# A change to a kernel

A Trainium2 kernel in raw Bass. Each change is traced through the code before it is run; then its result is given, and at the end why.

## The inputs

The reference program's inputs, by name, type and shape:

~~~text
x: float32 [128, 64, 128]
ctx_1024: float32 [128, 64, 128]
mask_1x1xSxS2_ik0: int32 [1, 1, 64, 64]
L0_attn_Wq: float32 [128, 128]
L0_attn_Wk: float32 [128, 128]
L0_attn_Wv: float32 [128, 128]
L0_attn_Wo: float32 [128, 128]
L0_xattn_Wq: float32 [128, 128]
L0_xattn_bq: float32 [128]
L0_xattn_Wk: float32 [128, 128]
L0_xattn_bk: float32 [128]
L0_xattn_Wv: float32 [128, 128]
L0_xattn_bv: float32 [128]
L0_xattn_Wo: float32 [128, 128]
L0_xattn_bo: float32 [128]
L0_ffn_gate_W: float32 [8, 128]
L0_ffn_gate_b: float32 [8]
L0_ffn_wi_W: float32 [512, 128]
L0_ffn_wi_b: float32 [512]
L0_ffn_wo_W: float32 [128, 512]
L0_ffn_wo_b: float32 [128]
L0_ffn_lora_A: float32 [8, 4, 128]
L0_ffn_lora_B: float32 [8, 512, 4]
L1_attn_Wq: float32 [128, 128]
L1_attn_bq: float32 [128]
L1_attn_Wk: float32 [128, 32]
L1_attn_bk: float32 [32]
L1_attn_Wv: float32 [128, 32]
L1_attn_bv: float32 [32]
L1_attn_Wc: float32 [32, 64]
L1_attn_We: float32 [64, 32]
L1_attn_Wo: float32 [128, 128]
L1_attn_bo: float32 [128]
L1_attn_gamma: float32 [128]
L1_attn_beta: float32 [128]
L1_xattn_Wq: float32 [128, 128]
L1_xattn_Wkv: float32 [256, 128]
L1_xattn_Wout: float32 [128, 128]
L1_xattn_lna_g: float32 [128]
L1_xattn_lna_b: float32 [128]
L1_xattn_lnb_g: float32 [8]
L1_xattn_lnb_b: float32 [8]
L1_xattn_Wqh: float32 [8, 8]
L1_xattn_bqh: float32 [8]
L1_xattn_Wkh: float32 [8, 8]
L1_xattn_bkh: float32 [8]
L1_xattn_Wvh: float32 [8, 8]
L1_xattn_bvh: float32 [8]
L1_xattn_theta: float32 []
L1_xattn_threshold: float32 []
L1_xattn_factor: float32 []
L1_xattn_temp: float32 []
L1_ffn_cn_w1: float32 [128, 128]
L1_ffn_cn_b1: float32 [128]
L1_ffn_cn_w2: float32 [128, 64]
L1_ffn_cn_b2: float32 [64]
L1_ffn_cn_w3: float32 [64, 32]
L1_ffn_cn_b3: float32 [32]
L1_ffn_cn_w4: float32 [32, 1]
L1_ffn_cn_b4: float32 [1]
L1_ffn_gc_w1: float32 [128, 64]
L1_ffn_gc_b1: float32 [64]
L1_ffn_gc_w2: float32 [64, 32]
L1_ffn_gc_b2: float32 [32]
L1_ffn_gc_w3: float32 [32, 1]
L1_ffn_gc_b3: float32 [1]
L1_ffn_adaptive_range: float32 [1]
L2_attn_m1_in_w: float32 [512, 128]
L2_attn_m1_conv_w: float32 [256, 4]
L2_attn_m1_conv_b: float32 [256]
L2_attn_m1_xproj_w: float32 [40, 256]
L2_attn_m1_dt_w: float32 [256, 8]
L2_attn_m1_dt_b: float32 [256]
L2_attn_m1_Alog: float32 [256, 16]
L2_attn_m1_D: float32 [256]
L2_attn_m1_out_w: float32 [128, 256]
L2_attn_m2_in_w: float32 [512, 128]
L2_attn_m2_conv_w: float32 [256, 4]
L2_attn_m2_conv_b: float32 [256]
L2_attn_m2_xproj_w: float32 [40, 256]
L2_attn_m2_dt_w: float32 [256, 8]
L2_attn_m2_dt_b: float32 [256]
L2_attn_m2_Alog: float32 [256, 16]
L2_attn_m2_D: float32 [256]
L2_attn_m2_out_w: float32 [128, 256]
L2_attn_norm_g: float32 [128]
L2_attn_norm_b: float32 [128]
L2_attn_ffn_g: float32 [128]
L2_attn_ffn_b: float32 [128]
L2_attn_ff1_w: float32 [512, 128]
L2_attn_ff1_b: float32 [512]
L2_attn_ff2_w: float32 [128, 512]
L2_attn_ff2_b: float32 [128]
L2_xattn_Wq: float32 [128, 512]
L2_xattn_Wk: float32 [128, 512]
L2_xattn_Wv: float32 [128, 512]
L2_xattn_Wo: float32 [512, 128]
L2_xattn_bo: float32 [128]
L2_ffn_w_router: float32 [128]
L2_ffn_W_qkv: float32 [384, 128]
L2_ffn_W_out: float32 [128, 128]
L2_ffn_g1: float32 [128]
L2_ffn_g2: float32 [128]
L2_ffn_W1: float32 [341, 128]
L2_ffn_W2: float32 [341, 128]
L2_ffn_W3: float32 [128, 341]
L3_attn_W_qkv: float32 [128, 4096]
L3_attn_W_out: float32 [2048, 128]
L3_xattn_wq_w: float32 [128, 128]
L3_xattn_wq_b: float32 [128]
L3_xattn_wk_w: float32 [128, 128]
L3_xattn_wk_b: float32 [128]
L3_xattn_wv_w: float32 [128, 128]
L3_xattn_wv_b: float32 [128]
L3_xattn_out_w: float32 [128, 128]
L3_xattn_out_b: float32 [128]
L3_ffn_router_w: float32 [128, 8]
L3_ffn_w1: float32 [8, 128, 256]
L3_ffn_w2: float32 [8, 256, 128]
~~~

## The kernel

This version passes the check below. Parts that the changes do not touch are left out, as marked.

~~~python
import math
from contextlib import ExitStack
import numpy as np
import concourse.bass as bass
from concourse import mybir
from concourse.alu_op_type import AluOpType as ALU
F32 = mybir.dt.float32
BF16 = mybir.dt.bfloat16
I32 = mybir.dt.int32
ACT = mybir.ActivationFunctionType
AX = mybir.AxisListType.X
P = 128
D = 128
S = 64
TPG = 4
GT = TPG * P
SPG = GT // S
BIG = 1e30
class Core:
    def __init__(self, nc, ctx, groups):
        def sb(name, shape, dt=F32):
            return ctx.enter_context(nc.sbuf_tensor(name, shape, dt))
        self.nc, self.NG, self.NT = nc, groups, groups * TPG
        pad = self.NT + 2 * TPG
        self.X = sb("X", [P, pad, D])
        self.Y = sb("Y", [P, pad, D])
        self.MV = sb("MV", [P, pad, 2])
        self.RS = sb("RS", [P, pad])
        self.NM = sb("NM", [P, pad])
# ... lines 30 to 32 left out
        self.ident = sb("ident", [P, P])
        self.ones = sb("ones", [P, P])
# ... lines 35 to 42 left out
    def sb(self, name, shape, dt=F32):
        return self.ctx.enter_context(self.nc.sbuf_tensor(f"{self.name}_{name}", shape, dt))
    def ps(self, name, shape):
        return self.ctx.enter_context(self.nc.psum_tensor(f"{self.name}_{name}", shape, F32))
    def sem(self, name):
        self.sems.append(self.nc.alloc_semaphore(name=f"{self.name}_{name}"))
        return self.sems[-1]
def bc(ap, shape):
    return ap.to_broadcast(shape)
# ... lines 52 to 55 left out
        steps = C.NT // ROW_TILES
        loaded, zeroed = sc.sem("loaded"), sc.sem("zeroed")
        x_loaded = [sc.sem(f"x_loaded{n}") for n in range(steps)]
        st = sc.sb("st", [P, ROW_TILES, 6])
        mv = sc.sb("mv", [P, ROW_TILES, 2])
        block = ctx.enter_context(nc.Block())
        @block.sync
        def _(sp):
            for n in range(steps):
                tiles = slice(n * ROW_TILES, (n + 1) * ROW_TILES)
                sp.dma_start(C.X[:, tiles, :], x.rearrange("(n p) d -> p n d", p=P)[:, tiles, :]).then_inc(x_loaded[n], 16)
            sp.dma_start(C.ident[:], constants["ident"]).then_inc(loaded, 16)
        @block.gpsimd
        def _(pool):
            nc.gpsimd.memset(C.Y[:], 0.0).then_inc(zeroed, 1)
            nc.gpsimd.memset(C.ones[:], 1.0).then_inc(zeroed, 1)
            nc.gpsimd.memset(C.X[:, C.NT:, :], 0.0).then_inc(zeroed, 1)
            nc.gpsimd.memset(C.MV[:, C.NT:, :], 0.0).then_inc(zeroed, 1)
        @block.vector
        def _(dve):
            for n in range(steps):
                dve.wait_ge(x_loaded[n], 16)
                row_stats(nc, dve, C, C.X, st, mv, n, ROW_TILES)
                dve.drain()
            dve.wait_ge(loaded, 16)
ROW_TILES = 16
# ... lines 82 to 90 left out
    def __init__(self, C, sc, eps, second=None):
        self.C, self.eps, self.second = C, eps, second
        self.shifted, self.rooted = sc.sem("shifted_var"), sc.sem("rooted_var")
    def dve(self, dve):
        C, nc = self.C, self.C.nc
        mean, var = C.MV[:, :, 0], C.MV[:, :, 1]
# ... lines 97 to 120 left out
        self.C, self.eps, self.mean_square = C, eps, mean_square
        self.shifted, self.rooted = sc.sem("shifted_var"), sc.sem("rooted_var")
    def dve(self, dve):
        C, nc = self.C, self.C.nc
        mean, var = C.MV[:, :, 0], C.MV[:, :, 1]
# ... lines 126 to 142 left out
NH, HD = 16, 8
NB = NH // 2
RG, HR = 4, 4
# ... lines 146 to 148 left out
def attn16_table(C, name, mode, W, kT_dram=None):
# ... lines 150 to 152 left out
    UC = UT * P
# ... lines 154 to 157 left out
        sb, ps, sem = sc.sb, sc.ps, sc.sem
# ... lines 159 to 175 left out
        xn, xnT = sb("xn", [P, UT, D]), sb("xnT", [P, 2, UC])
# ... lines 177 to 183 left out
        st, mv = sb("st", [P, UT, 6]), sb("mv", [P, TPG, 2])
        ps_s, ps_t = ps("ps_s", [P, RG, UT * HR * S]), ps("ps_t", [P, 2, 4 * P])
        ps_a, ps_b = ps("ps_a", [P, 512]), ps("ps_b", [P, 512])
# ... lines 187 to 191 left out
        seqs = lambda a: a.rearrange("p (s k) -> p s k", k=S)
        loaded, prepared = sem("loaded"), sem("prepared")
        kv_loaded = [sem("kv_loaded0"), sem("kv_loaded1")]
        xn_ready, xT_done, xT_ready = sem("xn_ready"), sem("xT_done"), sem("xT_ready")
# ... lines 196 to 204 left out
        out_done, out_read, scaled, begun = sem("out_done"), sem("out_read"), sem("scaled"), sem("begun")
        scales = NormScales(C, sc, 1e-5, 1e-6 if rank else None)
        block = ctx.enter_context(nc.Block())
        loads = [(wq, W["wq"]), (wo, W["wo"]), (wk, W["wk"]), (wv, W["wv"]), (hmask, W["hmask"])]
# ... lines 209 to 598 left out
            def normalise(w):
                dve.wait_ge(pv_done, w + 1)
                nc.vector.reciprocal(rden[:], o_acc[:, :, :, HD])
                dve.drain()
                tt(on[:].rearrange("p t (h e) -> p t h e", e=HD), o_acc[:, :, :, 0:HD],
                   bc(rden[:].unsqueeze(3), [P, UT, NH, HD]), ALU.mult).then_inc(on_ready, 1)
# ... lines 605 to 693 left out
def attn16_linear(C, name, W):
    nc = C.nc
    UC = UT * P
# ... lines 697 to 701 left out
        sb, ps, sem = sc.sb, sc.ps, sc.sem
# ... lines 703 to 706 left out
        both, bv32w = sb("both", [32, D]), sb("bv32w", [32, P])
        wk, wv, bk, bv = sb("wk", [P, D]), sb("wv", [P, D]), sb("bk", [P, 1]), sb("bv", [P, D])
        xn, xnT = sb("xn", [P, 2, UT, D]), sb("xnT", [P, 2, UC])
# ... lines 710 to 714 left out
        st, mv = sb("st", [P, UT, 6]), sb("mv", [P, TPG, 2])
        ps_s, ps_a, ps_b = ps("ps_s", [P, RG, 512]), ps("ps_a", [P, 2, UC]), ps("ps_b", [P, 512])
        ps_c, ps_t = ps("ps_c", [P, 512]), ps("ps_t", [P, 512])
# ... lines 718 to 720 left out
        seqs = lambda a: a.rearrange("p (s k) -> p s k", k=S)
        loaded, prepared, folded, read = sem("loaded"), sem("prepared"), sem("folded"), sem("read")
        xn_ready, xT_done, xT_ready = sem("xn_ready"), sem("xT_done"), sem("xT_ready")
# ... lines 724 to 727 left out
        out_done, out_read, scaled, begun = sem("out_done"), sem("out_read"), sem("scaled"), sem("begun")
        scales = NormScales(C, sc, 1e-5)
        block = ctx.enter_context(nc.Block())
        loads = [(we, W["we"]), (wcT, W["wcT"]), (wkT, W["wkT"]), (wvT, W["wvT"]), (bk32, W["bk"]), (bv32, W["bv"]),
                 (wq, W["wq"]), (bq, W["bq"]), (hmask, W["hmask"]), (triu, W["triu"]), (wo, W["wo"]), (bo, bc(W["bo"], [P, D]))]
# ... lines 733 to 735 left out
        def _(sp):
            for to, of in loads:
                sp.dma_start(to[:], of).then_inc(loaded, 16)
# ... lines 739 to 946 left out
            def normalise(w):
                dve.wait_ge(pv_done, w + 1)
                ts(rden[:], o_acc[:, :, :, HD], 1e-6, None, ALU.add)
                dve.drain()
                nc.vector.reciprocal(rden[:], rden[:])
                dve.drain()
                tt(on[:].rearrange("p t (h e) -> p t h e", e=HD), o_acc[:, :, :, 0:HD],
                   bc(rden[:].unsqueeze(3), [P, UT, NH, HD]), ALU.mult).then_inc(on_ready, 1)
# ... lines 955 to 991 left out
        self.C, self.nc, self.bank, self.src, self.scale, self.shift = C, C.nc, bank, src, scale, shift
        self.xn, self.xnT = sc.sb("xn", [P, TPG, D]), sc.sb("xnT", [P, GT])
        self.xn_ready, self.xT_done, self.xT_ready = sc.sem("xn_ready"), sc.sem("xT_done"), sc.sem("xT_ready")
# ... lines 995 to 1013 left out
def group_stats(nc, dve, C, src, st, mv, i):
    for p in range(TPG):
        nc.vector.bn_stats(st[:, p, :], src[:, i * TPG + p, :])
    dve.drain()
    for p in range(TPG):
        nc.vector.bn_aggr(mv[:, p, :], st[:, p, :])
    dve.drain()
    nc.vector.tensor_copy(C.MV[:, bass.ds(i * TPG, TPG), :], mv[:])
def rows(t, i):
    return t[:, bass.ds(i * TPG, TPG), :]
PAIR = 2 * TPG
# ... lines 1025 to 1030 left out
        st, mv = sc.sb("st", [P, PAIR, 6]), sc.sb("mv", [P, PAIR, 2])
        loaded, begun = sc.sem("loaded"), sc.sem("begun")
        normed, shifted, used = sc.sem("normed"), sc.sem("shifted"), sc.sem("used")
        scales = InnerScales(C, sc, 1e-5, False)
        block = ctx.enter_context(nc.Block())
        steps = C.NT // PAIR
        @block.sync
        def _(sp):
            sp.dma_start(gamma[:], gamma_d[:]).then_inc(loaded, 16)
            sp.dma_start(beta[:], beta_d[:]).then_inc(loaded, 16)
        @block.gpsimd
        def _(pool):
            pool.wait_ge(loaded, 32)
            pool.sem_inc(begun, 1)
            with pool.Fori(0, steps) as i:
                x = C.X[:, bass.ds(i * PAIR, PAIR), :]
                nc.gpsimd.tensor_tensor(x, x, bc(beta[:].unsqueeze(1), [P, PAIR, D]), ALU.add).then_inc(shifted, 1)
        @block.scalar
        def _(act):
            scales.act(act)
            with act.Fori(0, steps // 2) as i:
                for h in range(2):
                    act.wait_ge(used, i * 2 + h + 1)
                    for p in range(PAIR):
                        n = i * (2 * PAIR) + h * PAIR + p
                        last = nc.scalar.activation(y[:, h, p, :], C.Y[:, n, :], ACT.Identity, scale=C.RS2[:, bass.ds(n, 1)],
                                                    bias=C.NM2[:, bass.ds(n, 1)])
                    last.then_inc(normed, 1)
# ... lines 1059 to 1076 left out
def gated_ffn(C, name, W):
    nc = C.nc
    F = W["w1"].shape[1]
    chunks = [(f, min(P, F - f)) for f in range(0, F, P)]
    NF = len(chunks)
    with ExitStack() as ctx:
        sc = Scope(nc, ctx, name)
        sb, ps, sem = sc.sb, sc.ps, sc.sem
        w1, w2, w3 = sb("w1", [P, F]), sb("w2", [P, F]), sb("w3", [P, NF, D])
        g = sb("g", [P, 1])
        act_b, hid = sb("act", [P, NF, GT]), sb("hid", [P, NF, GT])
        st, mv = sb("st", [P, TPG, 6]), sb("mv", [P, TPG, 2])
        ps_j, ps_o = ps("ps_j", [P, GT]), ps("ps_o", [P, GT])
        ps_u, ps_v = ps("ps_u", [P, NF, GT]), ps("ps_v", [P, NF, GT])
        fr = Front(C, sc, ps_j, C.Y, C.RS2, None)
        loaded, folded = sem("loaded"), sem("folded")
# ... lines 1093 to 1095 left out
        block = ctx.enter_context(nc.Block())
        @block.sync
        def _(sp):
            for to, of in ((w1[:], W["w1"]), (w2[:], W["w2"]), (g[:], W["g"])):
                sp.dma_start(to, of).then_inc(loaded, 16)
            for c, (f, n) in enumerate(chunks):
                sp.dma_start(w3[0:n, c, :], W["w3"][f:f + n, :]).then_inc(loaded, 16)
# ... lines 1103 to 1123 left out
        def _(act):
            scales.act(act)
            fr.act(act, 0)
            with act.Fori(0, C.NG) as i:
                for c, (f, n) in enumerate(chunks):
                    act.wait_ge(gate_done, i * NF + c + 1)
                    nc.scalar.activation(act_b[0:n, c, :], ps_u[0:n, c, :], ACT.Silu).then_inc(gated, 1)
                fr.act(act, i + 1)
# ... lines 1132 to 1153 left out
NE = 8
# ... lines 1155 to 1166 left out
def lora_ffn(C, name, W):
    nc = C.nc
    F = W["wi"].shape[1]
    NF = F // P
    R = W["B"].shape[0] // NF
# ... lines 1172 to 1174 left out
        sb, ps, sem = sc.sb, sc.ps, sc.sem
        wi, wo, ga, lb = sb("wi", [P, F]), sb("wo", [P, NF, D]), sb("ga", [P, NE + R]), sb("lb", [P, P])
        gb, wib, wob, falling = sb("gb", [P, NE]), sb("wib", [P, NF]), sb("wob", [P, D]), sb("falling", [P, NE])
        xn, xnT = sb("xn", [P, TPG, D]), sb("xnT", [P, 2, GT])
# ... lines 1179 to 1182 left out
        st, mv = sb("st", [P, TPG, 6]), sb("mv", [P, TPG, 2])
        ps_j, ps_o = ps("ps_j", [P, GT]), ps("ps_o", [P, GT])
        ps_g, ps_l, ps_h = ps("ps_g", [P, TPG, NE + R]), ps("ps_l", [P, GT]), ps("ps_h", [P, NF, GT])
        loaded = sem("loaded")
        xn_ready, xT_done, xT_ready, biased = (sem(n) for n in ("xn_ready", "xT_done", "xT_ready", "biased"))
# ... lines 1188 to 1190 left out
        begun = sem("begun")
        scales = NormScales(C, sc, 1e-5)
        block = ctx.enter_context(nc.Block())
        loads = [(wi[:], W["wi"]), (wo[:], W["wo"].rearrange("(c p) d -> p c d", p=P)), (ga[:], W["ga"]), (lb[:], W["B"]),
                 (gb[:], W["gb"]), (wib[:], W["wib"]), (wob[:], W["wob"]), (falling[:], W["falling"])]
        n_loaded = 16 * len(loads)
        @block.sync
        def _(sp):
            for to, of in loads:
                sp.dma_start(to, of).then_inc(loaded, 16)
        @block.gpsimd
        def _(pool):
            pool.wait_ge(loaded, n_loaded)
            with pool.Fori(0, C.NG) as i:
                pool.wait_ge(xn_ready, i + 1)
                pool.sem_inc(begun, 1)
                nc.gpsimd.tensor_tensor(rows(C.X, i), rows(C.X, i), bc(wob[:].unsqueeze(1), [P, TPG, D]),
                                        ALU.add).then_inc(biased, 1)
# ... lines 1209 to 1306 left out
def topk_ffn(C, name, W):
    nc = C.nc
    F = W["w1"].shape[2]
    NF = F // P
    with ExitStack() as ctx:
        sc = Scope(nc, ctx, name)
        sb, ps, sem = sc.sb, sc.ps, sc.sem
        w1, w2, wr = sb("w1", [P, NE, F]), sb("w2", [P, NE, NF, D]), sb("wr", [P, NE])
# ... lines 1315 to 1321 left out
        st, mv = sb("st", [P, TPG, 6]), sb("mv", [P, TPG, 2])
        ps_j = ps("ps_j", [P, GT])
        ps_g = ps("ps_g", [P, TPG, NE])
        ps_h, ps_o = ps("ps_h", [P, 2, NF, GT]), ps("ps_o", [P, 2, GT])
        fr = Front(C, sc, ps_j, C.X, C.RS, C.NM)
        loaded = sem("loaded")
# ... lines 1328 to 1330 left out
        block = ctx.enter_context(nc.Block())
        loads = [(w1[:], W["w1"].rearrange("e d f -> d e f")),
                 (wr[:], W["wr"]), (falling[:], W["falling"])]
# ... lines 1334 to 1336 left out
        def _(sp):
            for to, of in loads:
                sp.dma_start(to, of).then_inc(loaded, 16)
# ... lines 1340 to 1371 left out
        def _(act):
            scales.act(act)
            fr.act(act, 0)
            with act.Fori(0, C.NG) as i:
                act.wait_ge(shifted, i + 1)
                nc.scalar.activation(prob[:], prob[:], ACT.Exp).then_inc(exped, 1)
                for e in range(NE):
                    act.wait_ge(hid_done, i * NE + e + 1)
                    if e >= 2:
                        act.wait_ge(out_done, i * NE + e - 1)
                    nc.scalar.activation(hid[:, e % 2, :, :], ps_h[:, e % 2, :, :], ACT.Silu).then_inc(hid_ready, 1)
                fr.act(act, i + 1)
# ... lines 1384 to 1433 left out
def attn64(C, name, W, groups_of_heads, q_per_kv, kT_dram=None):
# ... lines 1435 to 1446 left out
    MID = PER // 2
    PAIRS_ = 2 * HG
    NX = 2 * PAIRS_
    with ExitStack() as ctx:
        sc = Scope(nc, ctx, name)
        sb, ps, sem = sc.sb, sc.ps, sc.sem
# ... lines 1453 to 1457 left out
        xn, xnT = sb("xn", [P, TPG, D]), sb("xnT", [P, 2, GT])
# ... lines 1459 to 1463 left out
        st, mv = sb("st", [P, TPG, 6]), sb("mv", [P, TPG, 2])
        ps_s, ps_t, ps_o = ps("ps_s", [P, 2, GT]), ps("ps_t", [P, UT, GT]), ps("ps_o", [P, UT, GT])
        ps_out, ps_j = ps("ps_out", [P, TPG, D]), ps("ps_j", [P, GT])
# ... lines 1467 to 1515 left out
            def hold():
                pe.sem_inc(begun, 1)
# ... lines 1518 to 1660 left out
        def take_chunk(eng, copy, scaled, x, s, k):
            kind, n, ahead = chunks(s)[k]
            eng.wait_ge(proj_done, chunk_count(x, k))
            take(eng, copy, scaled, kind, n, (s // 2 + ahead) % 2, bank[k]).then_inc(taken[k % 2], 1)
# ... lines 1665 to 1670 left out
        def _(act):
# ... lines 1672 to 1675 left out
            def normalise_rows(g):
                for p in range(TPG):
                    n = g * TPG + p
                    last = nc.scalar.activation(xn[:, p, :], C.X[:, bass.ds(n, 1), :].rearrange("p a d -> p (a d)"), ACT.Identity,
                                                scale=C.RS[:, bass.ds(n, 1)], bias=C.NM[:, bass.ds(n, 1)])
                last.then_inc(xn_ready, 1)
            def rows_copy(g, gpar):
                act.wait_ge(xT_done, g + 1)
                nc.scalar.activation(xnT[:, gpar, :], ps_j[:], ACT.Copy).then_inc(xT_ready, 1)
            def probs_copy(x):
                act.wait_ge(pT_done, x + 1)
                nc.scalar.activation(pT[:].rearrange("p t j q -> p t (j q)"), ps_t[:], ACT.Copy).then_inc(pT_ready, 1)
# ... lines 1688 to 1690 left out
            def output_copy(x):
                act.wait_ge(oT_done, x + 1)
                nc.scalar.activation(oT[:].rearrange("p t j q -> p t (j q)"), ps_o[:], ACT.Copy).then_inc(oT_ready, 1)
# ... lines 1694 to 1713 left out
            for g in range(0, 2, HG) if HG <= 2 else range(1):
                if g:
                    act.wait_ge(xT_done, g)
# ... lines 1717 to 1728 left out
        def _(pool):
            def divide(x, par):
                pool.wait_ge(summed, x + 1)
                pool.sem_inc(begun, 1)
                nc.gpsimd.tensor_tensor(s1[:, par, :, :, :], s1[:, par, :, :, :], bc(den[:, par, :, :].unsqueeze(3), [P, UT, UH, S]),
                                        ALU.mult).then_inc(probs, 1)
            with pool.Fori(0, C.NG // 2) as i:
                for s in range(NX):
                    divide(i * NX + s, s % 2)
        @block.vector
        def _(dve):
# ... lines 1740 to 1796 left out
                        take_chunk(dve, dve_copy, dve_scaled, x, s, k)
            take_start(dve, dve_copy, dve_scaled, 1)
            for s in range(NX):
                slot(0, s, True)
            with dve.Fori(1, C.NG // 2) as i:
                for s in range(NX):
                    slot(i, s)
            residual(C.NG - 1)
NST = 2
# ... lines 1806 to 1959 stand in the diff
PADW = S + NTAP - 1
def mamba(C, name, W, first, B_rows):
    nc = C.nc
    AHEAD = 3
    SLOTS, CHUNK, BX, HS = 4, 2, 4, 4
    FREE_HALVES, FREE_STATES, FREE_ROWS = 3, SLOTS * CHUNK, 1
    with ExitStack() as ctx:
        sc = Scope(nc, ctx, name)
        sb, ps, sem = sc.sb, sc.ps, sc.sem
# ... lines 1969 to 1972 left out
        A, Dp = sb("A", [P, NHF, NS]), sb("Dp", [P, NHF])
# ... lines 1974 to 1977 left out
        xn, mark = sb("xn", [P, TPG, D]), sb("mark", [P, 4])
# ... lines 1979 to 1989 left out
        ps_j, ps_k = ps("ps_j", [P, GT]), ps("ps_k", [P, GT])
        bank = (ps_j, ps_k)
        loaded, prepared, a_ready = sem("loaded"), sem("prepared"), sem("a_ready")
        xn_ready, xT_done, hT_ready = sem("xn_ready"), sem("xT_done"), sem("hT_ready")
# ... lines 1994 to 2002 left out
        begun, scaled = sem("begun"), sem("scaled")
        scales = NormScales(C, sc, 1e-5, 1e-5) if first else None
        block = ctx.enter_context(nc.Block())
        loads = [(g, "g"), (be, "be"), (in_w, "in_w"), (taps, "taps"), (conv_b, "conv_b"), (xp, "xp"),
# ... lines 2007 to 2011 left out
        both = [P, NHF, GT]
        @block.sync
        def _(sp):
            for to, k in loads:
                sp.dma_start(to[:], W[k]).then_inc(loaded, 16)
            sp.dma_start(dt_w[rank_rows, :], W["dt_w"]).then_inc(loaded, 16)
            def store_B(j, par):
# ... lines 2019 to 2021 left out
                sp.sem_inc(begun, 1)
# ... lines 2023 to 2036 left out
        def _(pool):
            nc.gpsimd.memset(hT[:], 0.0).then_inc(prepared, 1)
            nc.gpsimd.memset(dBx[:], 0.0).then_inc(dBx_ready, FREE_STATES)
            pool.drain()
            def hold():
                pool.sem_inc(begun, 1)
            def multiply(to, one, other):
                return nc.gpsimd.tensor_tensor(to, one, other, ALU.mult)
            def state(j, s, par, in_prologue=False):
# ... lines 2046 to 2051 left out
                multiply(dBx[:, s % BX, :, :], dtx[:, par, :, :],
                         bc(Bs[:, slot, s % CHUNK, :].unsqueeze(1), both)).then_inc(dBx_ready, 1)
# ... lines 2054 to 2085 left out
        def _(pe):
            pe.wait_ge(loaded, n_loaded)
            pe.wait_ge(prepared, n_prepared)
            def turn(j):
                pe.wait_ge(xn_ready, j + 1)
# ... lines 2091 to 2096 left out
                last.then_inc(xT_done, 1)
# ... lines 2098 to 2186 left out
        def _(act):
# ... lines 2188 to 2192 left out
            seqs = lambda t: t.rearrange("p (s n) -> p s n", n=S)[:, :, 1:]
            def exponentials():
                nc.scalar.preload_act_table_set("natural_log_exp_and_others")
            def normalise(j):
                for p in range(TPG):
                    n = j * TPG + p
                    last = nc.scalar.activation(xn[:, p, :], C.X[:, n, :], ACT.Identity, scale=C.RS2[:, bass.ds(n, 1)],
                                                bias=C.NM2[:, bass.ds(n, 1)])
                last.then_inc(xn_ready, 1)
            def first_norm(i):
                for p in range(TPG):
                    n = i * TPG + p
                    last = nc.scalar.activation(C.Y[:, n, :], C.X[:, n, :], ACT.Identity, scale=C.RS[:, bass.ds(n, 1)],
                                                bias=C.NM[:, bass.ds(n, 1)])
                last.then_inc(Y_ready, 1)
            def copy_rows(j):
                act.wait_ge(xT_done, j + 1)
                nc.scalar.activation(hT[:, :, NTAP - 1:], ps_j[:].rearrange("p (s n) -> p s n", n=S), ACT.Identity,
                                     scale=g[:, 0:1], bias=be[:, 0:1]).then_inc(hT_ready, 1)
            def state(j, s, par):
                for m in range(NHF):
# ... lines 2214 to 2216 left out
                    nc.scalar.activation(seqs(ps_dA[:, h % 3, :]), seqs(dt[:, par, m, :]), ACT.Exp,
                                         scale=A[:, m, s:s + 1]).then_inc(decay, 1)
            def activate(j, par, in_loop):
                if in_loop:
                    act.wait_ge(y_added, j * NS - 2 * NS + 7)
                for m in range(NHF):
                    act.wait_ge(xs_done, j * NHF + m + 1)
                    nc.scalar.activation(xs[:, par, m, :], bank[m][:], ACT.Silu,
                                         bias=conv_b[:, m:m + 1]).then_inc(xs_ready, 1)
# ... lines 2226 to 2370 left out
        def _(act):
            with act.Fori(0, steps // 2) as i:
                for h in range(2):
                    act.wait_ge(joined, i * 2 + h + 1)
                    for p in range(PAIR):
                        n = i * (2 * PAIR) + h * PAIR + p
                        nc.scalar.activation(xn[:, h, p, :], C.X[:, n, :], ACT.Identity, scale=C.RS[:, bass.ds(n, 1)],
                                             bias=C.NM[:, bass.ds(n, 1)])
                    nc.scalar.activation(t[:, h, :, :], C.Y[:, bass.ds(i * (2 * PAIR) + h * PAIR, PAIR), :],
                                         ACT.Gelu).then_inc(activated, 1)
        @block.vector
        def _(dve):
            nc.vector.memset(st[:], 0.0).then_inc(joined, 1)
            nc.vector.memset(mv[:], 0.0).then_inc(joined, 1)
            dve.drain()
            with dve.Fori(0, steps // 2) as i:
                for h in range(2):
                    dve.wait_ge(activated, i * 2 + h + 1)
                    nc.vector.tensor_tensor(C.Y[:, bass.ds(i * (2 * PAIR) + h * PAIR, PAIR), :], xn[:, h, :, :],
                                            t[:, h, :, :], ALU.add).then_inc(joined, 1)
                    dve.drain()
                    row_stats(nc, dve, C, C.Y, st, mv, i * 2 + h, PAIR)
                    dve.drain()
def gelu_ffn(C, name, W):
    nc = C.nc
    F = W["w1"].shape[1]
    NF = F // P
# ... lines 2398 to 2414 left out
        def _(sp):
            for to, of in loads:
                sp.dma_start(to, of).then_inc(loaded, 16)
# ... lines 2418 to 2436 left out
        def _(act):
            scales.act(act)
            act.wait_ge(loaded, n_loaded)
            def copy_rows(j):
                act.wait_ge(fr.xT_done, j + 1)
                nc.scalar.activation(fr.xnT[:], ps_j[:], ACT.Identity, scale=g[:, 0:1],
                                     bias=be[:, 0:1]).then_inc(fr.xT_ready, 1)
            copy_rows(0)
            with act.Fori(0, C.NG) as i:
                for c in range(NF):
                    act.wait_ge(hid_done, i * NF + c + 1)
                    nc.scalar.activation(hid[:, c, :], ps_h[:, c, :], ACT.Gelu, bias=b1[:, c:c + 1]).then_inc(hid_ready, 1)
                copy_rows(i + 1)
# ... lines 2450 to 2464 left out
FT = 16
# ... lines 2466 to 2468 left out
FTILES = 16
# ... lines 2470 to 2472 left out
def focus_block(C, name, ctx_rows, W):
    nc = C.nc
    with ExitStack() as ctx:
# ... lines 2476 to 2541 left out
        def seqs(t):
            return t.rearrange("p (s t) -> p s t", t=FT)
# ... lines 2544 to 2962 left out
        def _(dve):
            tt, ts, stt = nc.vector.tensor_tensor, nc.vector.tensor_scalar, nc.vector.scalar_tensor_tensor
# ... lines 2965 to 3011 left out
            ts(rs[:, 1, :], mv[:, 1, :, 1], 1e-5, None, ALU.add).then_inc(row_shift, 1)
            for s in range(2):
                dve.wait_ge(row_scale, s + 1)
                stt(nm[:, s, :], mv[:, s, :, 0], -1.0, rs[:, s, :], ALU.mult, ALU.mult).then_inc(row_shift, 1)
            for w, r in ((weights["q"], turned_q), (weights["k"], turned_k)):
                pairs, turned = w[:].rearrange("p (n e) -> p n e", e=2), r[:].rearrange("p (n e) -> p n e", e=2)
# ... lines 3018 to 3030 left out
            ts(be_km[:], hmask[:], be_k[:, 0:1], None, ALU.mult).then_inc(prepared, 1)
# ... lines 3032 to 3068 left out
            def result(ph, n):
# ... lines 3070 to 3073 left out
                tt(got[it % 2][:, ch, :], ps_a[:, 0, :], rden[:], ALU.mult).then_inc(got_ready, 1)
# ... lines 3075 to 3128 left out
            def normal_y(i):
# ... lines 3130 to 3134 left out
                tt(hat[i % 2], ps_t[:, i % 2, :], spread[:, i % 2, :], ALU.mult).then_inc(l_scaled, 1)
                dve.drain()
                ts(hat[i % 2], hat[i % 2], lna_g[:, 0:1], lna_b[:, 0:1], ALU.mult, ALU.add).then_inc(l_hat, 1)
# ... lines 3138 to 3154 left out
            for c in range(FCHUNKS):
                dve.wait_ge(y_done, c + 1)
                tiles = xr[:, 4 * c:4 * c + 4, :]
                tt(tiles, tiles, ps_t[:, c % 2, :].rearrange("p (t d) -> p t d", d=D), ALU.add).then_inc(y_read, 1)
# ... lines 3159 to 3166 left out
def store_x(C, out):
    nc = C.nc
    with ExitStack() as ctx:
# ... lines 3170 to 3173 left out
        def _(sp):
            sp.dma_start(out.rearrange("(n p) d -> p n d", p=P), C.X[:, 0:C.NT, :]).then_inc(stored, 16)
            sp.wait_ge(stored, 16)
def constants():
# ... lines 3178 to 3182 left out
    row = np.arange(P)
# ... lines 3184 to 3196 left out
    c["table1"] = twice(m[:, None, None].astype(np.float32) * (1000.0 + dist))
    slopes = 0.5 ** np.arange(1, NH + 1)
    c["table3"] = twice(-np.maximum(pos[:, None] - pos[None, :], 0) * slopes[:, None, None].astype(np.float32))
    slopes = (2.0 ** (-2.0 ** -(math.log2(32) - 3))) ** np.arange(1, 33, dtype=np.float32)
    rel = pos[None, :] - pos[:, None]
    bias = np.where(rel <= 0, slopes.astype(np.float32)[:, None, None] * rel, np.float32(-BIG))
    bias = bias.reshape(4, 2, 2, 2, S, S).transpose(0, 2, 1, 3, 4, 5).reshape(32, S, S)
    c["table_a3"] = twice(bias).reshape(P, 4, UH, S)
    perm = np.zeros((P, P), np.float32)
    quarter = np.arange(D // 4)
# ... lines 3207 to 3212 stand in the diff
    c["pick_row"] = pick_row
    c["flip"] = np.kron(np.eye(2, dtype=np.float32), np.eye(S, dtype=np.float32)[::-1]).astype(np.float32)
    mel = np.linspace(0.0, 2595.0 * np.log10(1.0 + 4000.0 / 200.0), PAIRS)
    base = (200.0 * (10.0 ** (mel / 2595.0) - 1.0) / 1000.0).astype(np.float32)
    c["base"] = base[np.arange(P) % HD // 2].reshape(P, 1)
    head = np.kron(np.eye(NH), np.ones((HD, HD)))
    c["centre"] = (np.eye(P) - head / HD).astype(np.float32)
    c["mean8"] = (head / HD).astype(np.float32)
    c["centre_row"] = (np.eye(P) - np.ones((P, P)) / P).astype(np.float32)
# ... lines 3222 to 3230 left out
def layouts(v):
    t = lambda n: np.ascontiguousarray(v[n].T)
    col = lambda n: np.ascontiguousarray(v[n].reshape(-1, 1))
    row = lambda n: np.ascontiguousarray(v[n].reshape(1, -1))
# ... lines 3235 to 3328 left out
def pick(A, prefix, /, **names):
    return {k: A[n if n in A else prefix + n][:] for k, n in names.items()}
def blocks(C, A):
# ... lines 3332 to 3340 left out
    def l2_ffn():
        attn16_table(C, "f2", "rank", pick(A, "f2_", g1="g1", wr="wr", tril="tril", **qkvo))
        gated_ffn(C, "g2", pick(A, "f2_", w1="w1", w2="w2", w3="w3", g="g2"))
    def l0_ffn():
        lora_ffn(C, "f0", pick(A, "f0_", wi="wi", wo="wo", ga="ga", B="B", gb="gb", wib="wib", wob="wob", falling="falling"))
    def l3_ffn():
        topk_ffn(C, "f3", pick(A, "f3_", wr="wr", w1="w1", w2="w2", falling="falling"))
    def l1_xattn():
        names = ["w_q", "w_k", "w_v", "w_kh", "w_vh", "w_out", "w_qhT", "w_khT", "b_qh", "b_kh", "b_vh", "lna_g", "lna_b", "lnb_g",
                 "lnb_b", "theta", "temp", "thr", "factor", "base", "place", "hmask", "centre", "mean8", "centre_row", "mean_row",
                 "vmask", "wq_rows", "wk_rows"]
# ... lines 3352 to 3358 stand in the diff
            B_rows = C.nc.dram_tensor(d + "_B_rows", (2, NS, GT), F32, kind="Internal").ap()
            mamba(C, d, pick(A, d + "_", **{n: n for n in names}), d == "m1", B_rows)
        mamba_join(C, "mj")
        gelu_ffn(C, "m3", pick(A, "m3_", w1="w1", w2="w2", b1="b1", b2="b2", g="g", be="be"))
    def l2_xattn():
        attn64(C, "c2", pick(A, "c2_", wq="wq", wk="wk", wv="wv", wo="wo", bo="bo"), 1, 1, A["ctxT"])
    def l3_attn():
        attn64(C, "a3", pick(A, "a3_", wq="wq", wk="wk", wv="wv", wo="wo", table="table_a3"), 4, 2)
    def l3_xattn():
# ... lines 3368 to 3378 left out
def kernel(**inputs):
# ... lines 3380 to 3384 left out
    A = {k[3:]: nc.dram_tensor(k, a.shape, mybir.dt.from_np(a.dtype), kind="ExternalInput").ap() for k, a in arrays.items()}
# ... lines 3386 to 3390 left out
~~~

## The check

Each version is built for the chip and then run in the instruction-level simulator with its race detector on. The run must end, and the outputs must be finite and agree with the reference within bounds. A version can fail by a data race, a semaphore race, a deadlock, NaN or inf, wrong values, a read of memory that it has not written, or a refusal by the build. The simulator fills memory that was never written with NaN and refuses most reads of bytes that still belong to an earlier tile.

## Change 1, to the kernel above

~~~diff
--- before.py
+++ after.py
@@ -1806,154 +1806,230 @@
 CYCLES, LAYERS = 3, 4
 def coupled_ffn(C, name, W):
     nc = C.nc
-    widths = [D, D, D // 2, D // 4, D]
-    gwidths = [D, D // 2, D // 4, D]
+    NSET, NPAIR = 4, C.NG // 2
+    PT, PC = 2 * TPG, 2 * GT
+    PSEQ = PC // S
+    STEPS = 2 + 5 * CYCLES
+    OFFSET = [0, 4, 9, 13]
+    NSEQ = C.NT * 2
     with ExitStack() as ctx:
         sc = Scope(nc, ctx, name)
         sb, ps, sem = sc.sb, sc.ps, sc.sem
-        w = [sb(f"w{n}", [widths[n], widths[n + 1]]) for n in range(LAYERS)]
-        b = [sb(f"b{n}", [widths[n + 1], 1]) for n in range(LAYERS)]
-        gw = [sb(f"gw{n}", [gwidths[n], gwidths[n + 1]]) for n in range(3)]
-        gb = [sb(f"gb{n}", [gwidths[n + 1], 1]) for n in range(3)]
-        perm, reach = sb("perm", [P, P]), sb("reach", [P, 1])
-        reach2, offset = sb("reach2", [P, 1]), sb("offset", [P, 1])
-        xn = sb("xn", [P, NST * TPG, D])
-        cur, h, tf = sb("cur", [P, NST, GT]), sb("h", [P, NST, GT]), sb("tf", [P, NST, GT])
-        mean, gh, gf = sb("mean", [P, NST, SPG]), sb("gh", [P, NST * SPG]), sb("gf", [P, NST, SPG])
-        st, mv = sb("st", [P, TPG, 6]), sb("mv", [P, TPG, 2])
-        ps_j, ps_g = ps("ps_j", [P, GT]), ps("ps_g", [P, 512])
-        ps_c, ps_w, ps_b = ps("ps_c", [P, NST, GT]), ps("ps_w", [P, NST, GT]), ps("ps_b", [P, NST, GT])
-        loaded, prepared = sem("loaded"), sem("prepared")
-        xn_ready, xT_done, cur_ready, mean_ready = (sem(n) for n in ("xn_ready", "xT_done", "cur_ready", "mean_ready"))
-        g_done, g_act = sem("g_done"), sem("g_act")
-        l_done, l_act, tw_done, updated = sem("l_done"), sem("l_act"), sem("tw_done"), sem("updated")
-        back_done = sem("back_done")
-        begun = sem("begun")
+        w0, w1, w2, w3 = sb("w0", [P, P]), sb("w1", [P, S]), sb("w2", [P, 32]), sb("w3", [S, P])
+        b0, b1, b2, b3 = sb("b0", [P, 1]), sb("b1", [P, 1]), sb("b2", [S, 1]), sb("b3", [P, 1])
+        gw0, gw1, gw2 = sb("gw0", [P, S]), sb("gw1", [S, 32]), sb("gw2", [32, P])
+        gb0, gb1, gb2 = sb("gb0", [S, 1]), sb("gb1", [32, 1]), sb("gb2", [P, 1])
+        perm, reach, pick = sb("perm", [P, P]), sb("reach", [P, 1]), sb("pick", [P, 2])
+        reach3, reach7 = sb("reach3", [P, 1]), sb("reach7", [P, 1])
+        rs_pick, nm_pick = sb("rs_pick", [P, C.NT, 2]), sb("nm_pick", [P, C.NT, 2])
+        mean, gh0, gh1, gain = sb("mean", [P, NSEQ]), sb("gh0", [S, NSEQ]), sb("gh1", [32, NSEQ]), sb("gain", [P, NSEQ])
+        xn = sb("xn", [P, 2, PT, D])
+        cur, h0, h1, h2 = sb("cur", [P, NSET, PC]), sb("h0", [P, NSET, PC]), sb("h1", [P, NSET, GT]), sb("h2", [S, NSET, GT])
+        tt = sb("tt", [P, NSET, PC])
+        st = sb("st", [P, PT, 6])
+        bank = ps("bank", [P, NSET, 2, GT])
+        loaded, prepared, picked = sem("loaded"), sem("prepared"), sem("picked")
+        g_done, g_act, gain_ready = sem("g_done"), sem("g_act"), sem("gain_ready")
+        xn_ready = sem("xn_ready")
+        xT_done, cur_ready, back_done, back_read, l_done, l_act, blended, perm_done, updated = (
+            [sem(f"{n}{q}") for q in range(NSET)] for n in
+            ("xT_done", "cur_ready", "back_done", "back_read", "l_done", "l_act", "blended", "perm_done", "updated"))
         scales = NormScales(C, sc, 1e-5)
         block = ctx.enter_context(nc.Block())
-        loads = [(t[:], W[k]) for k, t in
-                 [(f"w{n}", w[n]) for n in range(4)] + [(f"b{n}", b[n]) for n in range(4)]
-                 + [(f"gw{n}", gw[n]) for n in range(3)] + [(f"gb{n}", gb[n]) for n in range(3)]
-                 + [("perm", perm), ("reach", reach)]]
+        loads = [(w0[:], W["w0"]), (w1[:], W["w1"]), (w2[0:S, :], W["w2"]), (w2[S:P, :], W["w2"]), (w3[0:32, :], W["w3"]),
+                 (w3[32:S, :], W["w3"]), (b0[:], W["b0"]), (b1[0:S, :], W["b1"]), (b1[S:P, :], W["b1"]), (b2[0:32, :], W["b2"]),
+                 (b2[32:S, :], W["b2"]), (b3[:], W["b3"]), (gw0[:], W["gw0"]), (gw1[:], W["gw1"]), (gw2[:], W["gw2"]),
+                 (gb0[:], W["gb0"]), (gb1[:], W["gb1"]), (gb2[:], W["gb2"]), (perm[:], W["perm"]), (reach[:], W["reach"]),
+                 (pick[:], W["pick"])]
         n_loaded = 16 * len(loads)
-        NL = CYCLES * LAYERS * NST
+        first = [j // NSET * STEPS + OFFSET[j % NSET] for j in range(NPAIR)]
+        slots = range(first[-1] + STEPS)
+        def steps(t):
+            return [(j, t - first[j]) for j in range(NPAIR) if 0 <= t - first[j] < STEPS]
+        def counts(j, n):
+            c, l = (n - 1) // 5, (n - 1) % 5
+            return j % NSET, j // NSET, c, l
         @block.sync
         def _(sp):
             for to, of in loads:
                 sp.dma_start(to, of).then_inc(loaded, 16)
-        def step(c, l, k):
-            return (c * LAYERS + l) * NST + k + 1
         @block.tensor
         def _(pe):
             pe.wait_ge(loaded, n_loaded)
-            def hold(rows_in):
-                if rows_in == S:
-                    pe.sem_inc(begun, 1)
-            with pe.Fori(0, C.NG // NST) as i:
-                pe.wait_ge(xn_ready, i + 1)
-                for k in range(NST):
-                    if k:
-                        pe.wait_ge(cur_ready, i * NST + k)
-                    for p in range(TPG):
-                        last = nc.tensor.transpose(ps_j[:, p * P:(p + 1) * P], xn[:, k * TPG + p, :], C.ident[:])
-                    last.then_inc(xT_done, 1)
-                for c in range(CYCLES):
-                    for l in range(LAYERS):
-                        for k in range(NST):
-                            if l:
-                                pe.wait_ge(l_act, i * NL + step(c, l - 1, k))
-                            elif c:
-                                pe.wait_ge(updated, i * CYCLES * NST + (c - 1) * NST + k + 1)
-                            else:
-                                pe.wait_ge(cur_ready, i * NST + k + 1)
-                            hold(widths[l])
-                            rhs = h[0:widths[l], k, :] if l else cur[:, k, :]
-                            nc.tensor.matmul(ps_c[0:widths[l + 1], k, :], w[l][:], rhs, start=True,
-                                             stop=True).then_inc(l_done, 1)
-                            if l == 0:
-                                nc.tensor.matmul(ps_w[:, k, :], perm[:], cur[:, k, :], start=True,
-                                                 stop=True).then_inc(tw_done, 1)
-                        if c == 0 and l < 3:
-                            if l == 0:
-                                pe.wait_ge(mean_ready, i + 1)
-                            else:
-                                pe.wait_ge(g_act, i * 3 + l)
-                            hold(gwidths[l])
-                            rhs = gh[0:gwidths[l], :] if l else mean[:].rearrange("p k s -> p (k s)")
-                            nc.tensor.matmul(ps_g[0:gwidths[l + 1], 0:NST * SPG], gw[l][:], rhs, start=True,
-                                             stop=True).then_inc(g_done, 1)
-                for k in range(NST):
-                    pe.wait_ge(updated, i * CYCLES * NST + (CYCLES - 1) * NST + k + 1)
-                    for p in range(TPG):
-                        last = nc.tensor.transpose(ps_b[:, k, p * P:(p + 1) * P], cur[:, k, p * P:(p + 1) * P], C.ident[:])
-                    last.then_inc(back_done, 1)
+            pe.wait_ge(picked, 1)
+            sums = bank[:, NSET - 1, 0, 0:NSEQ]
+            nc.tensor.matmul(sums, C.ones[:], nm_pick[:].rearrange("p n b -> p (n b)"), start=True, stop=False, skip_group_check=True)
+            for n in range(C.NT):
+                last = nc.tensor.matmul(sums[:, 2 * n:2 * n + 2], C.X[:, n, :], rs_pick[:, n, :], start=False, stop=True,
+                                        skip_group_check=True)
+            last.then_inc(g_done, 1)
+            def global_layer(n, to, w, of):
+                pe.wait_ge(g_act, n)
+                nc.tensor.matmul(to, w, of, start=True, stop=True).then_inc(g_done, 1)
+            def enter(j, q):
+                pe.wait_ge(xn_ready, j + 1)
+                if j >= NSET:
+                    pe.wait_ge(back_read[q], j // NSET)
+                for p in range(PT):
+                    last = nc.tensor.transpose(bank[:, q, p // TPG, p % TPG * P:(p % TPG + 1) * P], xn[:, j % 2, p, :], C.ident[:])
+                last.then_inc(xT_done[q], 1)
+            def layer0(q, r, c):
+                if c:
+                    pe.wait_ge(updated[q], r * CYCLES + c)
+                else:
+                    pe.wait_ge(cur_ready[q], r + 1)
+                for e in range(2):
+                    last = nc.tensor.matmul(bank[:, q, e, :], w0[:], cur[:, q, e * GT:(e + 1) * GT], start=True, stop=True)
+                last.then_inc(l_done[q], 1)
+            def layer1(q, done):
+                pe.wait_ge(l_act[q], done)
+                for e in range(2):
+                    last = nc.tensor.matmul(bank[S * e:S * e + S, q, 0, :], w1[:], h0[:, q, e * GT:(e + 1) * GT], start=True, stop=True)
+                last.then_inc(l_done[q], 1)
+            def layer2(q, done):
+                pe.wait_ge(l_act[q], done)
+                for e in range(2):
+                    last = nc.tensor.matmul(bank[32 * e:32 * e + 32, q, 1, :], w2[S * e:S * e + S, :], h1[S * e:S * e + S, q, :],
+                                            start=True, stop=True)
+                last.then_inc(l_done[q], 1)
+            def layer3(q, done):
+                pe.wait_ge(l_act[q], done)
+                for e in range(2):
+                    last = nc.tensor.matmul(bank[:, q, e, :], w3[32 * e:32 * e + 32, :], h2[32 * e:32 * e + 32, q, :],
+                                            start=True, stop=True)
+                last.then_inc(l_done[q], 1)
+            def twist(q, done):
+                pe.wait_ge(l_act[q], done)
+                for e in range(2):
+                    last = nc.tensor.matmul(bank[:, q, e, :], perm[:], cur[:, q, e * GT:(e + 1) * GT], start=True, stop=True)
+                last.then_inc(perm_done[q], 1)
+            def leave(q, r):
+                pe.wait_ge(updated[q], (r + 1) * CYCLES)
+                for p in range(PT):
+                    last = nc.tensor.transpose(bank[:, q, p // TPG, p % TPG * P:(p % TPG + 1) * P], cur[:, q, p * P:(p + 1) * P],
+                                               C.ident[:])
+                last.then_inc(back_done[q], 1)
+            for t in slots:
+                for j, n in steps(t):
+                    q, r, c, l = counts(j, n)
+                    done = (r * CYCLES + c) * 4 + l
+                    if n == 0:
+                        enter(j, q)
+                    elif n == STEPS - 1:
+                        leave(q, r)
+                    elif l == 0:
+                        layer0(q, r, c)
+                    elif l == 1:
+                        layer1(q, done)
+                    elif l == 2:
+                        layer2(q, done)
+                    elif l == 3:
+                        layer3(q, done)
+                    else:
+                        twist(q, done)
+                if t == 0:
+                    global_layer(1, bank[0:S, NSET - 1, 1, 0:NSEQ], gw0[:], mean[:])
+                if t == 1:
+                    global_layer(2, bank[0:32, NSET - 1, 0, 0:NSEQ], gw1[:], gh0[:])
+                if t == 2:
+                    global_layer(3, bank[:, NSET - 1, 1, 0:NSEQ], gw2[:], gh1[:])
         @block.scalar
         def _(act):
             scales.act(act)
             act.wait_ge(loaded, n_loaded)
-            with act.Fori(0, C.NG // NST) as i:
-                for k in range(NST):
-                    act.wait_ge(xT_done, i * NST + k + 1)
-                    nc.scalar.activation(cur[:, k, :], ps_j[:], ACT.Copy).then_inc(cur_ready, 1)
-                for c in range(CYCLES):
-                    for l in range(LAYERS):
-                        n = widths[l + 1]
-                        if c == 0 and l:
-                            act.wait_ge(g_done, i * 3 + l)
-                            m = gwidths[l]
-                            to = gf[:].rearrange("p k s -> p (k s)") if l == 3 else gh[0:m, :]
-                            nc.scalar.activation(to, ps_g[0:m, 0:NST * SPG], ACT.Sigmoid if l == 3 else ACT.Gelu,
-                                                 bias=gb[l - 1][:, 0:1]).then_inc(g_act, 1)
-                        for k in range(NST):
-                            act.wait_ge(l_done, i * NL + step(c, l, k))
-                            to, fn = (tf[:, k, :], ACT.Sigmoid) if l == 3 else (h[0:n, k, :], ACT.Gelu)
-                            nc.scalar.activation(to, ps_c[0:n, k, :], fn, bias=b[l][:, 0:1]).then_inc(l_act, 1)
+            act.wait_ge(prepared, 1)
+            def enter(q, r):
+                act.wait_ge(xT_done[q], r + 1)
+                nc.scalar.activation(cur[:, q, :], bank[:, q, :, :].rearrange("p e n -> p (e n)"), ACT.Copy).then_inc(cur_ready[q], 1)
+            def layer(q, done, l):
+                act.wait_ge(l_done[q], done + 1)
+                both = bank[:, q, :, :].rearrange("p e n -> p (e n)")
+                if l == 0:
+                    last = nc.scalar.activation(h0[:, q, :], both, ACT.Gelu, bias=b0[:, 0:1])
+                elif l == 1:
+                    last = nc.scalar.activation(h1[:, q, :], bank[:, q, 0, :], ACT.Gelu, bias=b1[:, 0:1])
+                elif l == 2:
+                    last = nc.scalar.activation(h2[:, q, :], bank[0:S, q, 1, :], ACT.Gelu, bias=b2[:, 0:1])
+                else:
+                    last = nc.scalar.activation(tt[:, q, :], both, ACT.Tanh, scale=0.5, bias=b3[:, 0:1])
+                last.then_inc(l_act[q], 1)
+            act.wait_ge(g_done, 1)
+            nc.scalar.activation(mean[:], bank[:, NSET - 1, 0, 0:NSEQ], ACT.Copy).then_inc(g_act, 1)
+            for t in slots:
+                for j, n in steps(t):
+                    q, r, c, l = counts(j, n)
+                    if n == 0:
+                        enter(q, r)
+                    elif n < STEPS - 1 and l < 4:
+                        layer(q, (r * CYCLES + c) * 4 + l, l)
+                if t == 0:
+                    act.wait_ge(g_done, 2)
+                    nc.scalar.activation(gh0[:], bank[0:S, NSET - 1, 1, 0:NSEQ], ACT.Gelu, bias=gb0[:, 0:1]).then_inc(g_act, 1)
+                if t == 1:
+                    act.wait_ge(g_done, 3)
+                    nc.scalar.activation(gh1[:], bank[0:32, NSET - 1, 0, 0:NSEQ], ACT.Gelu, bias=gb1[:, 0:1]).then_inc(g_act, 1)
+                if t == 2:
+                    act.wait_ge(g_done, 4)
+                    nc.scalar.activation(gain[:], bank[:, NSET - 1, 1, 0:NSEQ], ACT.Tanh, scale=0.5, bias=gb2[:, 0:1]).then_inc(g_act, 1)
+        @block.gpsimd
+        def _(pool):
+            pool.wait_ge(prepared, 1)
+            for j in range(NPAIR):
+                at = slice(j * PT, (j + 1) * PT)
+                if j >= 2:
+                    pool.wait_ge(xT_done[(j - 2) % NSET], (j - 2) // NSET + 1)
+                nc.gpsimd.tensor_tensor(xn[:, j % 2, :, :], C.X[:, at, :], bc(C.RS[:, at].unsqueeze(2), [P, PT, D]), ALU.mult)
+                pool.drain()
+                nc.gpsimd.tensor_tensor(xn[:, j % 2, :, :], xn[:, j % 2, :, :], bc(C.NM[:, at].unsqueeze(2), [P, PT, D]),
+                                        ALU.add).then_inc(xn_ready, 1)
         @block.vector
         def _(dve):
+            tensor, ts, stt = nc.vector.tensor_tensor, nc.vector.tensor_scalar, nc.vector.scalar_tensor_tensor
             scales.dve(dve)
+            nc.vector.memset(st[:], 0.0)
             dve.wait_ge(loaded, n_loaded)
-            nc.vector.tensor_scalar(reach2[:], reach[:], 2.0, None, ALU.mult)
-            nc.vector.tensor_scalar(offset[:], reach[:], -1.0, 0.1, ALU.mult, ALU.add)
-            nc.vector.memset(mv[:], 0.0)
+            every = [P, C.NT, 2]
+            tensor(rs_pick[:], bc(pick[:].unsqueeze(1), every), bc(C.RS[:, 0:C.NT].unsqueeze(2), every), ALU.mult)
+            tensor(nm_pick[:], bc(pick[:].unsqueeze(1), every), bc(C.NM[:, 0:C.NT].unsqueeze(2), every),
+                   ALU.mult).then_inc(picked, 1)
+            ts(reach3[:], reach[:], 0.3, None, ALU.mult)
+            ts(reach7[:], reach[:], 0.7, None, ALU.mult)
+            ts(gb2[:], gb2[:], 0.5, None, ALU.mult)
+            ts(b3[:], b3[:], 0.5, None, ALU.mult).then_inc(prepared, 1)
             dve.drain()
-            seqs = lambda t: t.rearrange("p (s n) -> p s n", n=S)
-            def normalise(j):
-                for p in range(NST * TPG):
-                    n = j * NST * TPG + p
-                    last = nc.vector.tensor_scalar(xn[:, p, :], C.X[:, n, :], C.RS[:, bass.ds(n, 1)],
-                                                   C.NM[:, bass.ds(n, 1)], ALU.mult, ALU.add)
-                last.then_inc(xn_ready, 1)
-            normalise(0)
-            with dve.Fori(0, C.NG // NST) as i:
-                for k in range(NST):
-                    dve.wait_ge(cur_ready, i * NST + k + 1)
-                    nc.vector.tensor_reduce(mean[:, k, :], seqs(cur[:, k, :]), AX, ALU.add)
-                dve.drain()
-                nc.vector.tensor_scalar(mean[:], mean[:], 1.0 / S, None, ALU.mult).then_inc(mean_ready, 1)
-                normalise(i + 1)
-                dve.wait_ge(g_act, i * 3 + 3)
-                nc.vector.tensor_scalar(gf[:], gf[:], 0.7, None, ALU.mult)
-                dve.drain()
-                for c in range(CYCLES):
-                    for k in range(NST):
-                        t = tf[:, k, :]
-                        dve.wait_ge(l_act, i * NL + step(c, 3, k))
-                        nc.vector.scalar_tensor_tensor(seqs(t), seqs(t), 0.3, bc(gf[:, k, :].unsqueeze(2), [P, SPG, S]),
-                                                       ALU.mult, ALU.add)
-                        dve.drain()
-                        nc.vector.tensor_scalar(t, t, reach2[:, 0:1], offset[:, 0:1], ALU.mult, ALU.add)
-                        dve.drain()
-                        dve.wait_ge(tw_done, i * CYCLES * NST + c * NST + k + 1)
-                        nc.vector.tensor_tensor(t, t, ps_w[:, k, :], ALU.mult)
-                        dve.drain()
-                        nc.vector.tensor_tensor(cur[:, k, :], cur[:, k, :], t, ALU.add).then_inc(updated, 1)
-                for k in range(NST):
-                    g = i * NST + k
-                    dve.wait_ge(back_done, i * NST + k + 1)
-                    nc.vector.tensor_tensor(rows(C.X, g), ps_b[:, k, :].rearrange("p (t d) -> p t d", d=D), rows(C.X, g),
-                                            ALU.add)
-                    dve.drain()
-                    group_stats(nc, dve, C, C.X, st, mv, g)
+            seqs = lambda a: a.rearrange("p (s n) -> p s n", n=S)
+            def blend(j, q, done):
+                dve.wait_ge(l_act[q], done)
+                stt(seqs(tt[:, q, :]), seqs(tt[:, q, :]), reach3[:, 0:1],
+                    bc(gain[:, j * PSEQ:(j + 1) * PSEQ].unsqueeze(2), [P, PSEQ, S]), ALU.mult, ALU.add)
+                dve.drain()
+            def update(q, r, c):
+                dve.wait_ge(perm_done[q], r * CYCLES + c + 1)
+                tensor(tt[:, q, :], tt[:, q, :], bank[:, q, :, :].rearrange("p e n -> p (e n)"), ALU.mult)
+                dve.drain()
+                tensor(cur[:, q, :], cur[:, q, :], tt[:, q, :], ALU.add).then_inc(updated[q], 1)
+            def leave(j, q, r):
+                dve.wait_ge(back_done[q], r + 1)
+                to = C.X[:, j * PT:(j + 1) * PT, :]
+                tensor(to, bank[:, q, :, :].rearrange("p e (t d) -> p (e t) d", d=D), to, ALU.add).then_inc(back_read[q], 1)
+                dve.drain()
+                for p in range(PT):
+                    nc.vector.bn_stats(st[:, p, :], C.X[:, j * PT + p, :])
+                dve.drain()
+                for p in range(PT):
+                    nc.vector.bn_aggr(C.MV[:, j * PT + p, :], st[:, p, :])
+            for t in slots:
+                for j, n in steps(t):
+                    q, r, c, l = counts(j, n)
+                    if n == STEPS - 1:
+                        leave(j, q, r)
+                    elif n and l == 3:
+                        blend(j, q, (r * CYCLES + c) * 4 + 4)
+                    elif n and l == 4:
+                        update(q, r, c)
+                if t == 2:
+                    dve.wait_ge(g_act, 4)
+                    ts(gain[:], gain[:], reach7[:, 0:1], 0.1, ALU.mult, ALU.add)
                     dve.drain()
 DI, NS, NTAP, DTR = 256, 16, 4, 8
 NHF = DI // P
@@ -3207,6 +3283,7 @@
     for to, of, sign in ((0, 2, 1), (1, 3, -1), (2, 0, -1), (3, 1, 1)):
         perm[of * 32 + quarter, to * 32 + quarter] = sign
     c["perm"] = perm
+    c["pick_mean"] = (row[:, None] // S == np.arange(2)[None, :]).astype(np.float32) / S
     pick_row = np.zeros((P, 2 * NS), np.float32)
     for part in (0, 64, 96):
         pick_row[part + np.arange(2 * NS), np.arange(2 * NS)] = 1
@@ -3352,7 +3429,7 @@
         focus_block(C, "x1", A["ctx"], pick(A, "x1_", **{n: n for n in names}))
     def l1_ffn():
         names = [f"{k}{n}" for k, m in (("w", 4), ("b", 4), ("gw", 3), ("gb", 3)) for n in range(m)]
-        coupled_ffn(C, "f1", pick(A, "f1_", perm="perm", reach="reach", **{n: n for n in names}))
+        coupled_ffn(C, "f1", pick(A, "f1_", perm="perm", reach="reach", pick="pick_mean", **{n: n for n in names}))
     def l2_attn():
         names = ("in_w", "taps", "conv_b", "xp", "dt_w", "dt_b", "A", "D", "out_w", "pick_row", "flip", "g", "be")
         for d in ("m1", "m2"):
~~~

### Trace

1. The diff in order.
 - Sizes: `NSET` 4, `PT` 8, `PC` 1024, `PSEQ` 16, `STEPS` 17, `OFFSET` 0/4/9/13.
 - SBUF: duplicated weights and biases (`w2`, `w3`, `b1`, `b2`), `rs_pick`, `nm_pick`, `mean`, `gh0`, `gh1`, `gain`, double-buffered `xn`, four-set `cur`, `h0`, `h1`, `h2`, `tt`.
 - PSUM: one `bank` of [P, 4, 2, 512].
 - Semaphores: nine lists of four, plus single ones.
 - PE: global sums, three global layers, unrolled pair steps. The `begun` increments go.
 - ACT: Copy, Gelu, Tanh. Pool: normalisation. DVE: picks, halved biases, blend, update, leave.
 - Constants and caller: `pick_mean`.

2. PSUM space. 4 × 2 × 512 × 4 bytes = 16 KiB per partition, exactly the eight banks, and the function allocates no other PSUM. Each matmul writes at most 512 fp32, one bank.

3. SBUF. `cur`, `h0`, `tt` take 16 KiB each, `h1` and `h2` 8 KiB each, `xn` 8 KiB: 72 KiB plus a few. The group count is not printed, so no total forms.

4. Schedule. For j=0, n=t: enter at 0, layers at 1 to 4, twist at 5, leave at 16. `counts(j, 16)` gives c=3, l=0, but every engine tests for the last step first or excludes it. n=0 gives l=4; DVE guards with `elif n and`. Pair 4 starts at 17, after pair 0's slot 16, so a set holds one pair at a time.

5. Local semaphores, q=0, r=0. Layer0 waits `cur_ready` 1. Layer1 has done=1, and ACT's layer 0 made `l_act` 1. Layer2 waits 2, layer3 waits 3, twist waits 4, so ACT's read of the banks is over each time. ACT waits `done + 1`, 1 to 4. `update` waits `perm_done` 1 and gives `updated` 1; c=1 layer0 waits `r * CYCLES + c` = 1. `leave` waits 3. At r=1 the first done is 13 for layer1, after twelve increments plus one. Pair 4's enter waits `back_read[0]` 1, given by DVE's read of the bank. The counts agree.

6. Does a buffer get rewritten early? `tt[q]` is next written by ACT after `updated`, layer0 and the following layers' `l_done`. `cur[q]` is written after `perm_done`, which follows the twist read. For the next pair, ACT's Copy follows `xT_done[q]`, behind PE's leave transposes in program order; the Trainium skill on TensorE says matmuls complete in program order. Closed.

7. `xn` slots. Pool j=2 waits `xT_done[0]` 1, j=3 `xT_done[1]` 1, j=4 `xT_done[2]` 1, j=6 `xT_done[0]` 2. Each is the transpose of pair j-2 that read the slot. A `pool.drain()` separates multiply and in-place add. Pool reads `C.X` of pair j before that pair's leave can write it, through `xn_ready`.

8. Global path in set 3. `start=True` over columns 0:NSEQ with the ones matrix sets the bits, then each tile's two columns accumulate with `start=False`; no other start touches bank half 0 meanwhile. `g_done` 1, ACT copies `mean` (`g_act` 1), layer 1 in half 1, `gh0` (2), layer 2 in half 0, `gh1` (3), layer 3 in half 1, `gain` (4). PE never waits for `g_act` 4: can `enter(3, 3)` at t=13 overwrite the bank under the gain read? PE at t=4 waits `l_act[0]` ≥ 3, incremented by ACT at t=3 after the gain activation at t=2. ACT is strict FIFO, so the read precedes t=13.

9. Deadlock at the front. PE waits `picked`, needing only DVE's scales and loads. ACT waits `prepared`, then `g_done` 1. PE t=0 waits `xn_ready` 1, from Pool after `prepared`. PE t=2 waits `g_act` 3, issued by ACT at the end of t=1. DVE t=2 waits `g_act` 4 with nothing of t≤2 behind it that others need. No cycle.

10. Arithmetic. Old factor: reach·(2(0.3s+0.7g)−1)+0.1. With 2s−1 = tanh(x/2), it is 0.3·reach·tanh + 0.7·reach·tanh_g + 0.1. New: `reach3` times `tt` plus `gain`, with `gain` = `reach7`·tanh + 0.1. The halved `b3` and `gb2` match `scale=0.5`, and `prepared` orders ACT after halving. Means: column 2n+b sums X·RS + NM over 64 rows and divides by S through `pick_mean`; pair j takes 16 columns. Equal to the old mean.

11. Operands. Layer1 writes partitions 0 and 64; layer2 reads `w2` and `h1` at the same partition S·e; layer3 reads both at 32·e. `w2[S:P]`, `w3[32:S]`, `b1[S:P]`, `b2[32:S]` are all loaded. The multiply in `update` has one PSUM input. Pool touches SBUF only. Wide reads of two banks are contiguous.

12. Layer2's two matmuls use row tiles 0-63 and 64-127 and write one bank, `bank[..., q, 1, :]`, in quadrants 0 and 1. Is that a collision? The PSUM page of the Trainium skill quotes a ban on different row tiles in one bank at the same time; its measured failure is for one bank × quadrant. The quadrants here differ, so the measured case is not met, yet the quoted rule leaves a risk. Layer3's row tiles go to different banks.

13. DVE neighbours. The old code had `dve.drain()` between `scales.dve(dve)` and the first read of `C.NM`. Now `rs_pick` and `nm_pick` read `C.RS` and `C.NM` after only a memset and the load wait. Whether `NormScales.dve` ends with a drain is in left-out lines; the printed lines prove no race. Later, blend, update and leave each drain between dependent operations, and `gain` is drained after scaling. `st` is rewritten only after leave's own drain.

14. The removed `begun` increments: no printed line waits on them in this function. New waits are on unshared semaphores with single producers, so no wait is met by two sources.

15. Forecast: counts, values and buffers hold. The riskiest new access is layer2's pair of row tiles in one bank, closed as far as printed by `bank[32 * e:32 * e + 32, q, 1, :]` naming separate quadrants; second is the undrained `C.NM` read. A pass is expected, with a race the likeliest alternative.

Verdict before the run: it passes the check (chance of passing: 66 in 100).

### Result

The version passed the check. It also gave the right result on a Trainium2 chip.

## Why change 1 passed

A near version failed with a data race:

~~~text
RaceCondition: Single-core race (core 0)
WRITE(f1_xn) without proper synchronization with prior op READ(f1_xn) which is PE instruction #17423, but this WRITE is only synchronized with PE instructions through #17357.
Prior Instruction I-15967 :  PE Matmult wait:S[f1_xn_ready]>=1 out=[dt.float32@f1_bank_set:[[4096, 128], [1, 128]]] in=[dt.float32@ident_set:[[128, 128], [1, 128]], dt.float32@f1_xn_set:[[2048, 128], [1, 128]]] start_tensor_calc=True stop_tensor_calc=True is_transpose=True tile_size=(128, 128) tile_position=(0, 0) 
[cut]
~~~

From that version to this one:

~~~diff
--- before.py
+++ after.py
@@ -1831,5 +1831,5 @@
         loaded, prepared, picked = sem("loaded"), sem("prepared"), sem("picked")
         g_done, g_act, gain_ready = sem("g_done"), sem("g_act"), sem("gain_ready")
-        xn_ready, turned = sem("xn_ready"), sem("turned")
+        xn_ready = sem("xn_ready")
         xT_done, cur_ready, back_done, back_read, l_done, l_act, blended, perm_done, updated = (
             [sem(f"{n}{q}") for q in range(NSET)] for n in
@@ -1874,5 +1874,4 @@
                     last = nc.tensor.transpose(bank[:, q, p // TPG, p % TPG * P:(p % TPG + 1) * P], xn[:, j % 2, p, :], C.ident[:])
                 last.then_inc(xT_done[q], 1)
-                pe.sem_inc(turned, 1)
             def layer0(q, r, c):
                 if c:
@@ -1979,5 +1978,5 @@
                 at = slice(j * PT, (j + 1) * PT)
                 if j >= 2:
-                    pool.wait_ge(turned, j - 1)
+                    pool.wait_ge(xT_done[(j - 2) % NSET], (j - 2) // NSET + 1)
                 nc.gpsimd.tensor_tensor(xn[:, j % 2, :, :], C.X[:, at, :], bc(C.RS[:, at].unsqueeze(2), [P, PT, D]), ALU.mult)
                 pool.drain()
~~~

The place most likely to break is reuse of the two `xn` slots. Pool overwrites slot `j % 2` for pair j, and PE must first have finished its transposes of pair j-2. `pool.wait_ge(xT_done[(j - 2) % NSET], (j - 2) // NSET + 1)` keeps this right, because `last.then_inc(xT_done[q], 1)` sits on the eighth transpose. Matmuls complete in program order, so that increment covers all eight.

The near version instead waited on `turned`, raised by a bare `pe.sem_inc(turned, 1)` after the transposes. The count was right: j=2 waited for 1. The Trainium skill's PSUM page gives the deciding rule: a sequencer-only increment waits for earlier instructions to be dispatched, while one attached to an engine instruction fires on completion.

The message agrees. The prior operation is a PE transpose reading `f1_xn`, instruction #17423, and the write was synchronized with PE only through #17357. That transpose waits for `f1_xn_ready` at 1, so it belongs to pair 0. The writer is cut off; likely it is Pool's first multiply for j=2, which reuses slot 0.

The trace in hindsight. Step 7 decided it: it listed the waits for j=2, 3, 4 and 6 and tied each to the transposes that read the slot. It did not say why an increment on the last transpose differs from a bare one. The pass, with the right chip result, supports step 12 on layer2's row tiles in separate quadrants of one bank, though one good chip result does not prove the overlap is always safe. Step 13 rested on left-out lines of `NormScales`; the checker found no race there.

To carry over. When a slot is handed back to another engine, check that the increment is attached to the last instruction that reads the slot, or to a later compute instruction or a drain of that engine; a bare `pe.sem_inc` with the right count, with no wait or explicit drain that covers the reads before it, shows only dispatch.
